# A change to a kernel

A Trainium2 kernel in Tile. Each change is traced through the code before it is run; then its result is given, and at the end why.

## The inputs

From the reference program:

~~~python
kernel_name = 'mk_macaron_d2_jaxref_r8_cc1d8a'
~~~

The reference program's inputs, by name, type and shape:

~~~text
L0_attn_in_features: float32 [8, 512, 128]
L0_attn_W_q: float32 [128, 128]
L0_attn_W_k: float32 [128, 128]
L0_attn_W_v: float32 [128, 128]
L0_attn_W_o: float32 [128, 128]
L0_ffn_router_w: float32 [128, 8]
L0_ffn_router_b: float32 [8]
L0_ffn_W1: float32 [8, 128, 512]
L0_ffn_b1: float32 [8, 512]
L0_ffn_W2: float32 [8, 512, 128]
L0_ffn_b2: float32 [8, 128]
L1_attn_rms_mix_w: float32 [128]
L1_attn_rms_ffn_w: float32 [128]
L1_attn_Wg: float32 [128, 128]
L1_attn_bg: float32 [128]
L1_attn_Wv: float32 [128, 128]
L1_attn_bv: float32 [128]
L1_attn_Wd: float32 [128, 128]
L1_attn_bd: float32 [128]
L1_attn_W_gate: float32 [384, 128]
L1_attn_W_up: float32 [384, 128]
L1_attn_W_out: float32 [128, 384]
L1_ffn_weight: float32 [128, 128]
L1_ffn_bias: float32 [128]
~~~

## The kernel

This version passes the check below. Parts that the changes do not touch are left out, as marked.

~~~python
# ... lines 1 to 4 stand in the diff
from concourse.bass import ts
from concourse._compat import with_exitstack
F32 = mybir.dt.float32
BF16 = mybir.dt.bfloat16
I32 = mybir.dt.int32
AF = mybir.ActivationFunctionType
ALU = mybir.AluOpType
AX = mybir.AxisListType
PSUM = bass.MemoryType.PSUM
P = 128
S = 512
NT = S // P
NE = 8
NFC = 4
NH, DK = 16, 8
NR = 4
# ... lines 21 to 33 stand in the diff
C_TILE = C_TRI + P
C_RESET = {}
C_MASK = C_TILE + NTX * NE
for n in SIZES:
    C_RESET[n] = C_MASK
    C_MASK += NE * n * NT
C_HEAD = C_MASK + NR
C_ALL = C_HEAD + 2 * NR
V_MIX, V_FFN, V_BG, V_BV, V_BD = range(5)
def weave(*streams):
    live = [[g, n, 0] for g, n in streams]
    while live:
        s = min(live, key=lambda v: v[2] / v[1])
        try:
            next(s[0])
            s[2] += 1
        except StopIteration:
            live.remove(s)
@with_exitstack
def kernel_body(
# ... lines 54 to 67 left out
    consts_bf: bass.AP,
    out: bass.AP,
):
    nc = tc.nc
    nb = x.shape[1] // S
    assert nb == 8
    scale = 1.0 / float(DK) ** 0.5
    cpool = ctx.enter_context(tc.tile_pool(name="const", bufs=1))
    xpool = ctx.enter_context(tc.tile_pool(name="xs", bufs=1))
    wk = ctx.enter_context(tc.tile_pool(name="wk", bufs=2))
# ... lines 78 to 84 stand in the diff
        xt = xpool.tile([P, NT, P], F32, tag=f"x{b}", name=f"x{b}")
        X.append(xt)
    def load_x(b):
        nc.sync.dma_start(
            out=X[b], in_=x[:, ts(b, S)].rearrange("p (t d) -> p t d", t=NT)
        )
    def const(name, ap, dtype=F32, eng=None):
# ... lines 92 to 151 stand in the diff
        tp = psum_row(f"tp_{name}")
        for t in range(NT):
            nc.tensor.transpose(tp[:, ts(t, P)], src[:, t, :], ident)
        return tp
    def power(v, eps, name):
        rs = small.tile([P, NT], F32, tag="rs", name=f"rs_{name}")
        nc.vector.tensor_scalar_add(rs, v, eps)
        nc.gpsimd.tensor_tensor(rs, rs, mhalf, ALU.pow)
        return rs
    def moments(src, name):
        st = small.tile([P, NT, nc.vector.BN_STATS_DIM], F32, tag="bst", name=f"st_{name}")
        mv = small.tile([P, NT, nc.vector.BN_AGGR_DIM], F32, tag="bmv", name=f"mv_{name}")
        for t in range(NT):
            nc.vector.bn_stats(out=st[:, t, :], in_=src[:, t, :])
        for t in range(NT):
            nc.vector.bn_aggr(out=mv[:, t, :], in_=st[:, t, :])
        return mv
    def normed(src, mv, rs, name, tag="u", bufs=2):
        u = wk.tile([P, NT, P], F32, tag=tag, name=f"{tag}_{name}", bufs=bufs)
        for t in range(NT):
            nc.vector.tensor_scalar(
                u[:, t, :], src[:, t, :], mv[:, t, 0:1], rs[:, t : t + 1],
                ALU.subtract, ALU.mult,
            )
        return u
    def layernorm(b, name, **kw):
# ... lines 178 to 186 stand in the diff
            nc.scalar.activation(ut, tp, AF.Copy, scale=scale)
        return ut
    def bcast(t, n):
        return t.unsqueeze(2).to_broadcast([P, t.shape[1], n])
    def first_of_max(l, name):
        GT = l.shape[1]
        rank = expert_rank[:, 0:GT, :]
        m = rt.tile([P, GT], F32, tag="rt_m", name=f"m_{name}")
        nc.vector.tensor_reduce(m, l, AX.X, ALU.max)
        k = rt.tile([P, GT, NE], F32, tag="rt_k", name=f"k_{name}", bufs=1)
# ... lines 197 to 203 left out
    def data_from(ins, others):
        for o in others:
            tc.add_manual_dep(
                ins.ins, o.ins.name,
                mybir.DependencyInfo(mybir.DependencyClass.Sync, mybir.DependencyReason.DATA),
                reason="rows",
            )
    def unordered(ins, key):
        tc.declare_no_dep(ins.ins, group=key, reason="rows of their own")
# ... lines 213 to 218 stand in the diff
        GT, NTL = len(bs) * NT, tiles_of(len(bs))
        restart = cst[:, C_RESET[len(bs)] : C_RESET[len(bs)] + NE * GT]
# ... lines 221 to 227 stand in the diff
            lp = psum_row(f"lp_{s}_{b}")
            for t in range(NT):
                nc.tensor.matmul(lp[:, ts(t, NE)], ut[:, ts(t, P)], rw_s, start=True, stop=True)
            nc.vector.tensor_tensor(
                lg[:, ts(n, NT), :], lp[:, 0 : NT * NE].rearrange("p (t e) -> p t e", e=NE),
                rb_s.unsqueeze(1).to_broadcast([P, NT, NE]), ALU.add,
            )
            us.append(u)
            yield
# ... lines 237 to 247 left out
        nc.tensor.matmul(in_tile, before, by_expert, start=True, stop=True)
# ... lines 249 to 258 left out
        big = 1.5 * 2.0**23
# ... lines 260 to 265 left out
        base = rt.tile([P, NE], F32, tag="rt_ba", name=f"base_{name}")
# ... lines 267 to 275 left out
        at = rt.tile([P, 2, GT], I32, tag="rt_at", name=f"at_{name}", bufs=2)
# ... lines 277 to 290 left out
        g1 = rt.tile([P, 2, GT], F32, tag="rt_g1", name=f"g1_{name}", bufs=2)
# ... lines 292 to 297 left out
        for n in range(len(bs)):
            for k in range(2):
                for t in range(NT):
                    i = n * NT + t
                    ins = nc.gpsimd.indirect_dma_start(
# ... lines 303 to 305 left out
                        bounds_check=NTL * TW - 1, oob_is_err=False,
                    )
                    scattered.append(unordered(ins, f"out{name}"))
                yield
        groups[s, g] = dict(at=at, gates=g1, eid=eid, scattered=scattered, stored=[])
    def moe_tiles(s, g):
        NTL = tiles_of(len(GROUPS[s][g]))
        state = groups[s, g]
        T = {}
# ... lines 315 to 321 stand in the diff
            xs = wk.tile([P, 2, P], F32, tag="xs", name=f"xs_{name}", bufs=4)
            ins = nc.sync.dma_start(
                out=xs, in_=rows_in[g][ts(i, TW), :].rearrange("(h p) c -> p h c", p=P)
            )
            data_from(ins, state["scattered"])
            T[i] = dict(wx=wx, xs=xs, name=name)
        def rows_turned(i):
            t = T[i]
            xp = psum_row(f"xp_{t['name']}")
            for h in range(2):
                nc.tensor.transpose(xp[:, ts(h, P)], t["xs"][:, h, :], ident)
            t["xt"] = wk.tile([P, TW], F32, tag="xt", name=f"xt_{t['name']}", bufs=3)
            nc.vector.tensor_copy(t["xt"], xp[:, 0:TW])
# ... lines 335 to 376 stand in the diff
        for i in range(3):
# ... lines 378 to 394 stand in the diff
        at, gates = state["at"], state["gates"]
        NTL = tiles_of(len(GROUPS[s][g]))
        for n, b in enumerate(GROUPS[s][g]):
            ys = []
            for k in range(2):
                y = wk.tile([P, NT, P], F32, tag=f"y{k}", name=f"y{k}_{s}_{b}")
                for t in range(NT):
                    i = n * NT + t
                    ins = nc.gpsimd.indirect_dma_start(
                        out=y[:, t, :], out_offset=None,
                        in_=rows_out[g][0 : NTL * TW, :],
                        in_offset=bass.IndirectOffsetOnAxis(ap=at[:, k, i : i + 1], axis=0),
                        bounds_check=NTL * TW - 1, oob_is_err=False,
                    )
                    data_from(ins, state["stored"])
                ys.append(y)
                yield
            for k in range(2):
                for t in range(NT):
                    i = n * NT + t
                    nc.vector.scalar_tensor_tensor(
# ... lines 416 to 438 stand in the diff
            k = roped(b, ut, wk_t, wks_t, "k")
            yield
            q = roped(b, ut, wq_t, wqs_t, "q")
            yield
            vp = psum_row(f"vp_{b}")
            for t in range(NT):
                nc.tensor.matmul(
                    vp[:, ts(t, P)], ut[:, ts(t, P)], wv_t, start=True, stop=True
# ... lines 447 to 453 stand in the diff
            b, r = units[n]
            qm = wk.tile([P, S], F32, tag="qm", name=f"qm_{b}_{r}", bufs=3)
            nc.scalar.activation(qm, Q[b]["q"], AF.Copy, scale=cst[:, C_MASK + r : C_MASK + r + 1])
            ka = wk.tile([P, S], F32, tag="ka", name=f"ka_{b}_{r}", bufs=3)
            c = C_HEAD + 2 * r
            nc.gpsimd.tensor_scalar(
# ... lines 460 to 490 stand in the diff
            st = turned(nstat[r], f"st_{b}_{r}")
# ... lines 492 to 529 stand in the diff
            hd5 = Q[b]["hd"].rearrange("p t (j r d) -> p t j r d", j=4, r=NR)
            nc.vector.tensor_tensor(
                hd5[:, :, :, r, :], av4[:, :, :, 0:DK],
                rd.to_broadcast([P, NT, 4, DK]), ALU.mult,
# ... lines 534 to 541 stand in the diff
                    y[:, ts(t, P)], ht[:, ts(t, P)], wo_t, start=True, stop=True
                )
# ... lines 544 to 601 stand in the diff
        sc = small.tile([P, 16], F32, tag="q_sc", name=f"sc_{name}")[:, 0:g]
        nc.vector.tensor_scalar(sc, am, 1.0 / 7.5, 1e-30, ALU.mult, ALU.max)
        rs = small.tile([P, 16], F32, tag="q_rs", name=f"rs_{name}")[:, 0:g]
        nc.vector.reciprocal(rs, sc)
        nsc = small.tile([P, 16], F32, tag="q_ns", name=f"nsc_{name}")[:, 0:g]
        nc.vector.tensor_scalar_mul(nsc, sc, -1.0)
        def work(k, dtype=F32):
            t = wk.tile([P, 16, FB], dtype, tag=f"a{k}", name=f"q{k}_{name}")
            return t[:, 0:g, :]
        def along(t):
            return t.unsqueeze(2).to_broadcast([P, g, FB])
        y = work(0)
        nc.gpsimd.tensor_tensor(y, src, along(rs), ALU.mult)
        iz, iv = work(1, I32), work(2, I32)
        nc.vector.tensor_scalar(
            iz, y.bitcast(I32), 0x7F800000, 0x7F800000, ALU.bitwise_xor, ALU.bitwise_and
# ... lines 618 to 632 stand in the diff
        wd = quantized(wq8_s.rearrange("p (g k) -> p g k", k=FB), P // FB, "w")
        wdp = psum_row("wdp")
        nc.tensor.transpose(wdp[:, 0:P], wd.rearrange("p g k -> p (g k)"), ident)
# ... lines 636 to 642 stand in the diff
        yield
# ... lines 644 to 649 stand in the diff
        xb = X[b].rearrange("p t d -> p (t d)")
        nc.vector.scalar_tensor_tensor(xb, yp, 0.5, xb, ALU.mult, ALU.add)
        yield
    def vec(i):
        return vec_s[:, i : i + 1]
# ... lines 655 to 717 stand in the diff
        yield from mix(b)
        yield from fp6(b, 5)
        nc.sync.dma_start(
# ... lines 721 to 732 stand in the diff
                except StopIteration:
# ... lines 734 to 758 stand in the diff
    pos = np.minimum(np.arange(S), 255).astype(np.float32)
    theta = np.float32(10000.0) ** (-2.0 * np.arange(DK // 2, dtype=np.float32) / np.float32(DK))
    ang = pos[None, :] * theta.astype(np.float32)[:, None]
    p = np.arange(P)
    pair = (p % DK) // 2
    c = np.zeros((P, C_ALL), np.float32)
    sign = np.where(p % 2 == 0, -1, 1)[:, None]
    rope = np.concatenate([np.cos(ang)[pair], np.sin(ang)[pair] * sign], axis=1)
# ... lines 767 to 769 left out
    for n, at in C_RESET.items():
# ... lines 771 to 781 left out
def kernel(**inputs):
    import numpy as np
    import concourse.bacc as bacc
    from concourse.bass_utils import run_bass_kernel_spmd
    a = {k: np.asarray(v) for k, v in inputs.items()}
    x = a["L0_attn_in_features"]
    nb = x.shape[0]
    swap = np.arange(P) ^ 1
    wq, wk, wv, wo = (a[f"L0_attn_W_{n}"] for n in "qkvo")
    c, rope, cbf = _constants()
    vecs = ["L1_attn_rms_mix_w", "L1_attn_rms_ffn_w", "L1_attn_bg", "L1_attn_bv", "L1_attn_bd"]
# ... lines 793 to 801 stand in the diff
        "rw": a["L0_ffn_router_w"],
        "rb": a["L0_ffn_router_b"],
        "wattn": np.concatenate([wq.T, wq[swap].T, wk.T, wk[swap].T, wv.T, wo.T], axis=1),
        "wmix": np.concatenate([a[n].T for n in mix], axis=1),
        "wout": a["L1_attn_W_out"].T.reshape(NGF, P, P).transpose(1, 0, 2),
        "vecs": np.stack([a[n] for n in vecs], axis=1),
        "bq": a["L1_ffn_bias"],
        "wq8": a["L1_ffn_weight"],
        "consts": c,
        "rope": rope,
# ... lines 812 to 815 left out
    for name, v in given.items():
# ... lines 817 to 819 left out
        args.append(nc.dram_tensor(f"in_{name}", v.shape, dt, kind="ExternalInput").ap())
    args.append(nc.dram_tensor("out_x", (P, nb * S), F32, kind="ExternalOutput").ap())
# ... lines 822 to 826 left out
~~~

## The check

Each version is built for the chip and then run in the instruction-level simulator with its race detector on. The run must end, and the outputs must be finite and agree with the reference within bounds. A version can fail by a data race, a semaphore race, a deadlock, NaN or inf, wrong values, a read of memory that it has not written, or a refusal by the build. The simulator fills memory that was never written with NaN and refuses most reads of bytes that still belong to an earlier tile. Tile gives a tile its slot at its first write; tiles of one tag take their slots in the order in which the code first writes them, while other ready work may be reordered; a deadlock over slots is found when the kernel is built.

## Change 1, to the kernel above

~~~diff
--- before.py
+++ after.py
@@ -1,4 +1,5 @@
 from contextlib import ExitStack
+from itertools import islice
 import concourse.bass as bass
 import concourse.tile as tile
 from concourse import mybir
@@ -21,13 +22,15 @@
 FB = 32
 NGF = 3
 TW = 256
-GROUPS = {0: [[0, 1], [2, 3, 4, 5, 6, 7]], 2: [[0, 1, 2, 3], [4, 5, 6, 7]]}
+GROUPS = {0: [[0, 1, 2], [3, 4, 5, 6, 7]], 2: [[0, 1, 2, 3, 4], [5, 6, 7]]}
 SIZES = sorted({len(g) for gs in GROUPS.values() for g in gs})
 GTX = SIZES[-1] * NT
 def tiles_of(n):
     return 2 * n * S // TW + NE - 1
 NTX = tiles_of(SIZES[-1])
-E_W1, E_W2, E_B1, E_B2, E_ALL = 0, NFC * P, 2 * NFC * P, 2 * NFC * P + NFC, 2 * NFC * P + 8
+E_W1, E_W2, E_B2, E_B1 = 0, NFC * P, 2 * NFC * P, 2 * NFC * P + P
+E_ALL = E_B1 + NFC
+NWIDE = 10
 C_ID = 0
 C_WT = C_ID + P
 C_TRI = C_WT + GTX * NE
@@ -78,7 +81,7 @@
     small = ctx.enter_context(tc.tile_pool(name="small", bufs=4))
     rt = ctx.enter_context(tc.tile_pool(name="rt", bufs=2))
     dram = ctx.enter_context(tc.tile_pool(name="dram", bufs=1, space=bass.MemoryType.DRAM))
-    p_big = ctx.enter_context(tc.tile_pool(name="p_big", bufs=3, space=PSUM))
+    p_ps = ctx.enter_context(tc.tile_pool(name="p_ps", bufs=6, space=PSUM))
     p_sm = ctx.enter_context(tc.tile_pool(name="p_sm", bufs=2, space=PSUM))
     X = []
     for b in range(nb):
@@ -92,60 +95,79 @@
         t = cpool.tile(list(ap.shape), dtype, tag=name, name=name)
         (eng or nc.sync).dma_start(out=t, in_=ap)
         return t
+    ctx.enter_context(tc.manual_schedule())
     load_x(0)
     cst = const("cst", consts)
     load_x(1)
     rw_s = const("rw_s", rw)
     rb_s = cpool.tile([P, NE], F32, tag="rb_s", name="rb_s")
     nc.sync.dma_start(out=rb_s, in_=rb.partition_broadcast(P))
+    load_x(2)
     ident = cst[:, C_ID : C_ID + P]
     expert_rank = cst[:, C_WT : C_WT + GTX * NE].rearrange("p (t e) -> p t e", e=NE)
     before = cst[:, C_TRI : C_TRI + P]
     tile_no = cst[:, C_TILE : C_TILE + NTX * NE].rearrange("p (i e) -> p i e", e=NE)
     mhalf = cpool.tile([P, NT], F32, tag="mhalf", name="mhalf")
     nc.gpsimd.memset(mhalf, -0.5)
+    zero = cpool.tile([P, P], F32, tag="zero", name="zero")
+    nc.gpsimd.memset(zero, 0.0)
     ones = cpool.tile([P, P], F32, tag="ones", name="ones")
     nc.gpsimd.memset(ones, 1.0)
-    zero = cpool.tile([P, P], F32, tag="zero", name="zero")
-    nc.gpsimd.memset(zero, 0.0)
     rows_in, rows_out = [], []
     for g in range(2):
         n = max(tiles_of(len(gs[g])) for gs in GROUPS.values()) * TW
-        t = dram.tile([n, P], F32, tag=f"rows_in{g}", name=f"rows_in{g}")
+        rows_in.append(dram.tile([n, P], F32, tag=f"rows_in{g}", name=f"rows_in{g}"))
+        rows_out.append(dram.tile([n, P], F32, tag=f"rows_out{g}", name=f"rows_out{g}"))
+    def clear_rows(g):
+        n = rows_in[g].shape[0]
         nc.sync.dma_start(
-            out=t.rearrange("(n p) c -> p n c", p=P),
+            out=rows_in[g].rearrange("(n p) c -> p n c", p=P),
             in_=zero.unsqueeze(1).to_broadcast([P, n // P, P]),
         )
-        rows_in.append(t)
-        t = dram.tile([n, P], F32, tag=f"rows_out{g}", name=f"rows_out{g}")
-        rows_out.append(t)
-        if g == 0:
-            for b in range(2, nb):
-                load_x(b)
+    clear_rows(0)
+    for b in range(3, nb):
+        load_x(b)
+    def const_tile(name, ap, dtype=F32):
+        return cpool.tile(list(ap.shape), dtype, tag=name, name=name)
+    rest_of_consts = {}
+    for name, ap, dtype in (
+        ("rope", rope, F32), ("wattn", wattn, F32), ("cbf", consts_bf, BF16),
+        ("vec", vecs, F32), ("wq8", wq8, F32), ("wmix", wmix, F32), ("wout", wout, F32),
+    ):
+        rest_of_consts[name] = (const_tile(f"{name}_s", ap, dtype), ap)
+    rope_s, wattn_s, cbf, vec_s, wq8_s, wmix_s, wout_s = (t for t, _ in rest_of_consts.values())
+    half_bq = cpool.tile([P, P], F32, tag="half_bq", name="half_bq")
+    half_vec = cpool.tile([P, 2], F32, tag="half_vec", name="half_vec")
+    def load_rest():
+        clear_rows(1)
+        for t, ap in rest_of_consts.values():
+            nc.sync.dma_start(out=t, in_=ap)
+        nc.sync.dma_start(out=half_bq, in_=bq.partition_broadcast(P))
     nstat, vpad = [], []
+    for r in range(NR):
+        nstat.append(cpool.tile([P, NT, P], F32, tag=f"nstat{r}", name=f"nstat{r}"))
+    for k in range(2):
+        vpad.append(cpool.tile([P, NT * NH, 32], F32, tag=f"vpad{k}", name=f"vpad{k}"))
     def clear_for_attention():
-        for r in range(NR):
-            t = cpool.tile([P, NT, P], F32, tag=f"nstat{r}", name=f"nstat{r}")
-            tc.keep_in_program_order(nc.gpsimd.memset(t, 0.0))
-            nstat.append(t)
-        for k in range(2):
-            t = cpool.tile([P, NT * NH, 32], F32, tag=f"vpad{k}", name=f"vpad{k}")
-            tc.keep_in_program_order(nc.gpsimd.memset(t, 0.0))
-            tc.keep_in_program_order(nc.gpsimd.memset(t[:, :, DK : DK + 1], 1.0))
-            vpad.append(t)
-    rope_s = const("rope_s", rope)
-    cbf = const("cbf", consts_bf, BF16)
-    wattn_s = const("wattn_s", wattn)
-    vec_s = const("vec_s", vecs)
-    wq8_s = const("wq8_s", wq8)
-    wmix_s = const("wmix_s", wmix)
-    wout_s = const("wout_s", wout)
-    half_bq = cpool.tile([P, P], F32, tag="half_bq", name="half_bq")
-    nc.sync.dma_start(out=half_bq, in_=bq.partition_broadcast(P))
-    nc.gpsimd.tensor_scalar_mul(half_bq, half_bq, 0.5)
+        for t in nstat:
+            nc.gpsimd.memset(t, 0.0)
+            yield
+        for t in vpad:
+            nc.gpsimd.memset(t, 0.0)
+            yield
+            nc.gpsimd.memset(t[:, :, DK : DK + 1], 1.0)
+            yield
+        nc.gpsimd.tensor_scalar_mul(half_bq, half_bq, 0.5)
+        nc.gpsimd.tensor_scalar_mul(half_vec[:, 0:1], vec_s[:, V_BG : V_BG + 1], 0.5)
+        nc.gpsimd.tensor_scalar_mul(half_vec[:, 1:2], vec_s[:, V_BD : V_BD + 1], 0.5)
+        yield
     cos, sin = rope_s[:, 0:S], rope_s[:, S : 2 * S]
     ident_bf, neg_nm = cbf[:, 0:P], cbf[:, P : 2 * P]
     wq_t, wqs_t, wk_t, wks_t, wv_t, wo_t = (wattn_s[:, ts(i, P)] for i in range(6))
+    def bank(name):
+        return p_ps.tile([P, S], F32, tag="ps", name=name)
+    def wide(name, dtype=F32):
+        return wk.tile([P, E_ALL], dtype, tag="wide", name=name, bufs=NWIDE)
     def psum_row(name):
         return p_sm.tile([P, S], F32, tag="sm", name=name)
     def turned(src, name):
@@ -178,9 +200,19 @@
         mv = moments(X[b], name)
         rs = power(mv[:, :, 1], 1e-5, name)
         return normed(X[b], mv, rs, name, **kw)
-    def by_feature(src, name, scale=None):
+    def normed_act(src, mv, rs, name, tag="u"):
+        nb_ = small.tile([P, NT], F32, tag="nbias", name=f"nb_{tag}_{name}")
+        nc.vector.scalar_tensor_tensor(nb_, mv[:, :, 0], -1.0, rs, ALU.mult, ALU.mult)
+        u = wk.tile([P, NT, P], F32, tag=tag, name=f"{tag}_{name}", bufs={"um": 5, "u": 2, "xn": 4}[tag])
+        for t in range(NT):
+            nc.scalar.activation(
+                u[:, t, :], src[:, t, :], AF.Identity,
+                scale=rs[:, t : t + 1], bias=nb_[:, t : t + 1],
+            )
+        return u
+    def by_feature(src, name, scale=None, tag="uT"):
         tp = turned(src, name)
-        ut = wk.tile([P, S], F32, tag="uT", name=f"uT_{name}")
+        ut = wk.tile([P, S], F32, tag=tag, name=f"uT_{name}")
         if scale is None:
             nc.scalar.copy(ut, tp)
         else:
@@ -213,6 +245,7 @@
         tc.add_to_no_dep_group(key, ins.ins)
         return ins
     groups = {}
+    done = set()
     def moe_front(s, g):
         name = f"{s}_{g}"
         bs = GROUPS[s][g]
@@ -221,7 +254,12 @@
         lg = rt.tile([P, GT, NE], F32, tag="rt_l", name=f"lg_{name}")
         us = []
         for n, b in enumerate(bs):
-            u = layernorm(b, f"{s}_{b}", tag="um", bufs=6)
+            while s > 0 and (s - 1, b) not in done:
+                yield
+            mv = moments(X[b], f"{s}_{b}")
+            rs = power(mv[:, :, 1], 1e-5, f"{s}_{b}")
+            yield
+            u = normed_act(X[b], mv, rs, f"{s}_{b}", tag="um")
             yield
             ut = by_feature(u, f"{s}_{b}")
             yield
@@ -315,7 +353,7 @@
         def load(i):
             name = f"{s}_{g}_{i}"
             e = nc.sync.value_load(state["eid"][0:1, i : i + 1], min_val=0, max_val=NE - 1)
-            wx = wk.tile([P, E_ALL], F32, tag="wx", name=f"wx_{name}", bufs=5)
+            wx = wide(f"wx_{name}")
             nc.sync.dma_start(
                 out=wx, in_=wexp[bass.ds(e, 1), :, :].rearrange("o p c -> p (o c)")
             )
@@ -335,42 +373,40 @@
         def first(i):
             t = T[i]
             wx = t["wx"]
-            hp = p_big.tile([P, NFC, TW], F32, tag="big", name=f"hp_{t['name']}")
-            hs = wk.tile([P, NFC, TW], F32, tag="hs", name=f"hs_{t['name']}", bufs=2)
-            for fc in range(NFC):
-                nc.tensor.matmul(
-                    hp[:, fc, :], wx[:, E_W1 + fc * P : E_W1 + (fc + 1) * P], t["xt"],
-                    start=True, stop=True,
-                )
-            for fc in range(NFC):
-                bias = wx[:, E_B1 + fc : E_B1 + fc + 1]
-                if fc % 2 == 0:
-                    nc.scalar.activation(hs[:, fc, :], hp[:, fc, :], AF.Relu, bias=bias)
-                else:
-                    nc.vector.tensor_scalar(
-                        hs[:, fc, :], hp[:, fc, :], bias, 0.0, ALU.add, ALU.max
+            hs = wide(f"hs_{t['name']}")[:, 0 : NFC * TW].rearrange("p (f n) -> p f n", f=NFC)
+            for half in range(2):
+                hp = bank(f"hp{half}_{t['name']}").rearrange("p (f n) -> p f n", f=2)
+                for k in range(2):
+                    fc = 2 * half + k
+                    nc.tensor.matmul(
+                        hp[:, k, :], wx[:, E_W1 + fc * P : E_W1 + (fc + 1) * P], t["xt"],
+                        start=True, stop=True,
                     )
+                for k in range(2):
+                    fc = 2 * half + k
+                    bias = wx[:, E_B1 + fc : E_B1 + fc + 1]
+                    if fc < 3:
+                        nc.scalar.activation(hs[:, fc, :], hp[:, k, :], AF.Relu, bias=bias)
+                    else:
+                        nc.vector.tensor_scalar(
+                            hs[:, fc, :], hp[:, k, :], bias, 0.0, ALU.add, ALU.max
+                        )
             t["hs"] = hs
         def second(i):
-            t = T[i]
+            t = T.pop(i)
             wx = t["wx"]
-            yp = p_big.tile([P, NFC, TW], F32, tag="big", name=f"yp_{t['name']}")
-            for fc in range(NFC):
-                nc.tensor.matmul(
-                    yp[:, 0, :], wx[:, E_W2 + fc * P : E_W2 + (fc + 1) * P],
-                    t["hs"][:, fc, :], start=(fc == 0), stop=(fc == NFC - 1),
-                )
-            t["yb"] = wk.tile([P, TW], F32, tag="yb", name=f"yb_{t['name']}", bufs=3)
-            nc.scalar.activation(
-                t["yb"], yp[:, 0, :], AF.Identity, bias=wx[:, E_B2 : E_B2 + 1]
-            )
-        def back(i):
-            t = T.pop(i)
-            yt = psum_row(f"yt_{t['name']}")
+            yp = bank(f"yp_{t['name']}")[:, 0:TW].rearrange("p (h d) -> p h d", h=2)
             for h in range(2):
-                nc.tensor.transpose(yt[:, ts(h, P)], t["yb"][:, ts(h, P)], ident)
+                for fc in range(NFC):
+                    nc.tensor.matmul(
+                        yp[:, h, :], t["hs"][:, fc, ts(h, P)],
+                        wx[:, E_W2 + fc * P : E_W2 + (fc + 1) * P],
+                        start=(fc == 0), stop=(fc == NFC - 1),
+                    )
             yo = wk.tile([P, 2, P], F32, tag="yo", name=f"yo_{t['name']}", bufs=3)
-            nc.vector.tensor_copy(yo, yt[:, 0:TW].rearrange("p (h d) -> p h d", h=2))
+            nc.vector.tensor_tensor(
+                yo, yp, wx[:, E_B2:E_B1].unsqueeze(1).to_broadcast([P, 2, P]), ALU.add
+            )
             state["stored"].append(nc.sync.dma_start(
                 out=rows_out[g][ts(i, TW), :].rearrange("(h p) c -> p h c", p=P), in_=yo
             ))
@@ -378,17 +414,15 @@
             load(i)
         rows_turned(0)
         yield
-        for i in range(NTL + 2):
+        for i in range(NTL + 1):
+            if i < NTL:
+                first(i)
+            if i + 1 < NTL:
+                rows_turned(i + 1)
+            if i >= 1:
+                second(i - 1)
             if i + 3 < NTL:
                 load(i + 3)
-            if i < NTL:
-                first(i)
-            if 0 <= i - 2:
-                back(i - 2)
-            if i + 1 < NTL:
-                rows_turned(i + 1)
-            if 0 <= i - 1 < NTL:
-                second(i - 1)
             yield
     def moe_combine(s, g):
         state = groups.pop((s, g))
@@ -416,23 +450,30 @@
                         X[b][:, t, :], ys[k][:, t, :], gates[:, k, i : i + 1], X[b][:, t, :],
                         ALU.mult, ALU.add,
                     )
+            done.add((s, b))
             yield
     def attention(bs, s):
         units = [(b, r) for b in bs for r in range(NR)]
+        N = len(units)
+        PIECES_A = [[(3, 0)], [(2, 0), (0, 3 * P)], [(1, 0)]]
+        PIECES_C = [[(0, 0)], [(1, 0), (3, 3 * P)], [(2, 0)]]
         Q = {}
         U = {}
         def roped(b, ut, w_a, w_b, n):
-            pa = p_big.tile([P, 2, S], F32, tag="big", name=f"pp_{n}_{b}")
-            nc.tensor.matmul(pa[:, 0, :], w_a, ut, start=True, stop=True)
-            nc.tensor.matmul(pa[:, 1, :], w_b, ut, start=True, stop=True)
-            ta = wk.tile([P, S], F32, tag=f"a{4 if n == 'q' else 5}", name=f"ta_{n}_{b}")
-            nc.vector.tensor_tensor(ta, pa[:, 0, :], cos, ALU.mult)
-            tb = wk.tile([P, S], F32, tag="a0", name=f"tb_{n}_{b}")
-            nc.vector.tensor_tensor(tb, pa[:, 1, :], sin, ALU.mult)
+            pa, pb = bank(f"pa_{n}_{b}"), bank(f"pb_{n}_{b}")
+            nc.tensor.matmul(pa, w_a, ut, start=True, stop=True)
+            nc.tensor.matmul(pb, w_b, ut, start=True, stop=True)
+            ta = wk.tile([P, S], F32, tag=f"a{0 if n == 'q' else 1}", name=f"ta_{n}_{b}")
+            nc.vector.tensor_tensor(ta, pa, cos, ALU.mult)
+            tb = wk.tile([P, S], F32, tag="a2", name=f"tb_{n}_{b}")
+            nc.vector.tensor_tensor(tb, pb, sin, ALU.mult)
             nc.gpsimd.tensor_tensor(ta, ta, tb, ALU.add)
             return ta
         def pre(b):
-            u = layernorm(b, f"{s}_{b}")
+            mv = moments(X[b], f"{s}_{b}")
+            rs = power(mv[:, :, 1], 1e-5, f"{s}_{b}")
+            yield
+            u = normed_act(X[b], mv, rs, f"{s}_{b}", tag="u")
             yield
             ut = by_feature(u, f"{s}_{b}")
             yield
@@ -447,7 +488,7 @@
                 )
             v = vpad[b % 2]
             nc.scalar.copy(v[:, :, 0:DK], vp.rearrange("p (a d) -> p a d", d=DK))
-            hd = wk.tile([P, NT, P], F32, tag="a2", name=f"hd_{b}")
+            hd = wk.tile([P, NT, P], F32, tag="a3", name=f"hd_{b}")
             Q[b] = dict(q=q, k=k, v=v, hd=hd)
             yield
         def masked(n):
@@ -460,31 +501,26 @@
                 ka, Q[b]["k"], cst[:, c : c + 1], cst[:, c + 1 : c + 2], ALU.mult, ALU.add
             )
             U[n] = dict(qm=qm, ka=ka, pms={})
-        def heads(name, stat, mov, m, lo, hi, stop):
-            pair = []
-            for jp in range(2):
-                sc = p_big.tile([P, 2, S], F32, tag="big", name=f"{name}_{jp}")
-                for k in range(2):
-                    rows = slice(32 * (2 * jp + k), 32 * (2 * jp + k) + 32)
-                    nc.tensor.matmul(
-                        sc[:, k, 0 : hi - lo], stat[rows, ts(m, P)], mov[rows, lo:hi],
-                        start=True, stop=stop,
-                    )
-                pair.append(sc)
-            return pair
-        def maxima(n, i):
+        def scores(sc, h, stat, mov, m, lo, hi, at, stop):
+            rows = slice(32 * h, 32 * h + 32)
+            nc.tensor.matmul(
+                sc[:, at : at + hi - lo], stat[rows, ts(m, P)], mov[rows, lo:hi],
+                start=True, stop=stop,
+            )
+        def maxima(n, p, h):
             b, r = units[n]
-            w = (i + 1) * P
-            pair = heads(f"sa_{b}_{r}_{i}", U[n]["qm"], Q[b]["k"], i, 0, w, False)
-            for sc in pair:
-                for k in range(2):
-                    nc.tensor.matmul(
-                        sc[:, k, w - P : w], ident_bf, neg_nm, start=False, stop=True
-                    )
-            for jp, sc in enumerate(pair):
-                at = 64 * jp + DK * ((r + 1) % NR)
+            sc = bank(f"sa_{b}_{r}_{p}_{h}")
+            c = 32 * h + DK * ((r + 1) % NR)
+            for i, at in PIECES_A[p]:
+                w = (i + 1) * P
+                scores(sc, h, U[n]["qm"], Q[b]["k"], i, 0, w, at, False)
+                nc.tensor.matmul(
+                    sc[:, at + w - P : at + w], ident_bf, neg_nm, start=False, stop=True
+                )
+            for i, at in PIECES_A[p]:
                 nc.vector.tensor_reduce(
-                    nstat[r][:, i, at : at + 33 : 32], sc[:, :, 0:w], AX.X, ALU.max, negate=True
+                    nstat[r][:, i, c : c + 1], sc[:, at : at + (i + 1) * P],
+                    AX.X, ALU.max, negate=True,
                 )
         def shifted(n):
             b, r = units[n]
@@ -492,38 +528,44 @@
             qa = wk.tile([P, S], F32, tag="qa", name=f"qa_{b}_{r}", bufs=3)
             nc.vector.tensor_tensor(qa, U[n]["qm"], st, ALU.add)
             U[n]["qa"] = qa
-        def weights(n, m):
+        def weights(n, p, h):
             b, r = units[n]
-            w = S - m * P
-            pair = heads(f"sb_{b}_{r}_{m}", U[n]["ka"], U[n]["qa"], m, m * P, S, True)
-            pms = []
-            for jp, sc in enumerate(pair):
-                pm = wk.tile([P, 2, S], F32, tag="pm", name=f"pm_{b}_{r}_{m}_{jp}", bufs=5)
-                nc.scalar.activation(pm[:, :, 0:w], sc[:, :, 0:w], AF.Exp, scale=scale)
-                nc.gpsimd.affine_select(
-                    out=pm[:, :, 0:P], in_=pm[:, :, 0:P], pattern=[[0, 2], [1, P]],
-                    compare_op=ALU.is_ge, fill=0.0, base=0, channel_multiplier=-1,
+            sc = bank(f"sb_{b}_{r}_{p}_{h}")
+            for m, at in PIECES_C[p]:
+                scores(sc, h, U[n]["ka"], U[n]["qa"], m, m * P, S, at, True)
+            pms = U[n]["pms"]
+            if (p, h // 2) not in pms:
+                pms[p, h // 2] = wide(f"pm_{b}_{r}_{p}_{h // 2}")[:, 0 : 2 * S].rearrange(
+                    "p (k n) -> p k n", k=2
                 )
-                pms.append(pm)
-            U[n]["pms"][m] = pms
-        def values(n, m):
+            pm = pms[p, h // 2]
+            w = S if p < 2 else 2 * P
+            nc.scalar.activation(pm[:, h % 2, 0:w], sc[:, 0:w], AF.Exp, scale=scale)
+            if h % 2 == 1:
+                for _, at in PIECES_C[p]:
+                    dg = pm[:, :, at : at + P]
+                    nc.gpsimd.affine_select(
+                        out=dg, in_=dg, pattern=[[0, 2], [1, P]],
+                        compare_op=ALU.is_ge, fill=0.0, base=0, channel_multiplier=-1,
+                    )
+        def values(n):
             b, r = units[n]
-            if m == 0:
-                U[n]["av"] = psum_row(f"av_{b}_{r}")
-            av, pms = U[n]["av"], U[n]["pms"].pop(m)
-            w = S - m * P
-            for j in range(4):
-                nc.tensor.matmul(
-                    av[32 * j : 32 * j + 32, m * P :],
-                    Q[b]["v"][:, m * NH + NR * j + r, :],
-                    pms[j // 2][:, j % 2, 0:w],
-                    start=(m == 0), stop=(m == NT - 1),
-                )
+            av = psum_row(f"av_{b}_{r}")
+            for p in range(3):
+                for m, at in PIECES_C[p]:
+                    for j in range(4):
+                        nc.tensor.matmul(
+                            av[32 * j : 32 * j + 32, m * P :],
+                            Q[b]["v"][:, m * NH + NR * j + r, :],
+                            U[n]["pms"][p, j // 2][:, j % 2, at : at + S - m * P],
+                            start=(m == 0), stop=(m == 2),
+                        )
+            avs = wk.tile([P, NT, P], F32, tag="a4", name=f"avs_{b}_{r}")
+            nc.scalar.copy(avs.rearrange("p t d -> p (t d)"), av)
+            U[n]["avs"] = avs
         def divided(n):
             b, r = units[n]
-            avs = wk.tile([P, NT, P], F32, tag="a1", name=f"avs_{b}_{r}")
-            nc.scalar.copy(avs.rearrange("p t d -> p (t d)"), U[n]["av"])
-            avt = turned(avs, f"avt_{b}_{r}")
+            avt = turned(U[n]["avs"], f"avt_{b}_{r}")
             av4 = avt.rearrange("p (t j d) -> p t j d", t=NT, j=4)
             rd = small.tile([P, NT, 4, 1], F32, tag="rd", name=f"rd_{b}_{r}")
             nc.vector.reciprocal(rd, av4[:, :, :, DK : DK + 1])
@@ -534,8 +576,9 @@
             )
             del U[n]
         def post(b):
-            ht = wk.tile([P, S], F32, tag="a3", name=f"ht_{b}")
+            ht = wk.tile([P, S], F32, tag="uT", name=f"ht_{b}")
             nc.scalar.copy(ht, turned(Q[b]["hd"], f"hd_{b}"))
+            yield
             y = psum_row(f"y_{b}")
             for t in range(NT):
                 nc.tensor.matmul(
@@ -544,58 +587,39 @@
             xb = X[b].rearrange("p t d -> p (t d)")
             nc.vector.tensor_tensor(xb, xb, y, ALU.add)
             del Q[b]
-        yield from pre(bs[0])
+            done.add((1, b))
+            yield
+        for _ in pre(bs[0]):
+            yield
         masked(0)
-        for i in range(NT):
-            maxima(0, i)
-            yield
-        shifted(0)
-        masked(1)
-        maxima(1, 0)
-        maxima(1, 1)
-        yield
-        N = len(units)
-        nxt = None
-        for n in range(N):
-            b, r = units[n]
-            if r == 0 and bs.index(b) + 1 < len(bs):
-                nxt = pre(bs[bs.index(b) + 1])
-            def ahead():
-                if nxt is not None:
-                    next(nxt, None)
-            weights(n, 0)
-            if n + 1 < N:
-                maxima(n + 1, 2)
-            if n > 0:
-                values(n - 1, NT - 1)
-                divided(n - 1)
-                if r == 0:
-                    post(units[n - 1][0])
-            ahead()
-            yield
-            weights(n, 1)
-            if n + 1 < N:
-                maxima(n + 1, 3)
-            values(n, 0)
-            yield
-            weights(n, 2)
-            if n + 1 < N:
-                shifted(n + 1)
-            if n + 2 < N:
-                masked(n + 2)
-                maxima(n + 2, 0)
-            values(n, 1)
-            ahead()
-            yield
-            weights(n, 3)
-            if n + 2 < N:
-                maxima(n + 2, 1)
-            values(n, 2)
-            yield
-        values(N - 1, NT - 1)
-        divided(N - 1)
-        post(bs[-1])
-        yield
+        side = []
+        for t in range(-4, 3 * N + 6):
+            if t >= 0 and t % 12 == 0 and t // 12 + 1 < len(bs):
+                side.append(pre(bs[t // 12 + 1]))
+            if (t + 6) % 3 == 0 and 0 < (t + 6) // 3 < N:
+                masked((t + 6) // 3)
+            a, c = t + 4, t
+            for h in range(4):
+                if a < 3 * N:
+                    maxima(a // 3, a % 3, h)
+                if 0 <= c < 3 * N:
+                    weights(c // 3, c % 3, (h + 2) % 4)
+                if h == 1:
+                    if (t + 1) % 3 == 0 and 0 <= (t + 1) // 3 < N:
+                        shifted((t + 1) // 3)
+                    if t >= 4 and (t - 4) % 3 == 0 and (t - 4) // 3 < N:
+                        divided((t - 4) // 3)
+            if t >= 3 and t % 3 == 0 and (t - 3) // 3 < N:
+                values((t - 3) // 3)
+            if t >= 14 and (t - 2) % 12 == 0:
+                side.append(post(bs[(t - 2) // 12 - 1]))
+            for g in list(side):
+                if next(g, side) is side:
+                    side.remove(g)
+            yield
+        for g in side:
+            for _ in g:
+                yield
     def quantized(src, g, name):
         am = small.tile([P, 16], F32, tag="q_am", name=f"am_{name}")[:, 0:g]
         nc.vector.tensor_reduce(am, src, AX.X, ALU.max, apply_absolute_value=True)
@@ -618,15 +642,15 @@
         )
         nc.vector.tensor_scalar(iz, iz, 0x40000000, 0x01000000, ALU.min, ALU.add)
         nc.vector.tensor_scalar(iv, iz, -1.0, 0x7F000000, ALU.mult, ALU.add)
-        z = work(3)
-        nc.vector.tensor_tensor(z, y, iz.bitcast(F32), ALU.mult)
-        r, d = work(4), work(5)
+        z = iz.bitcast(F32)
+        nc.vector.tensor_tensor(z, y, z, ALU.mult)
+        r = work(3)
         big = 1.5 * 2.0**23
         nc.vector.tensor_scalar(r, z, big, big, ALU.add, ALU.subtract)
-        nc.gpsimd.tensor_tensor(d, r, z, ALU.subtract)
-        nc.vector.scalar_tensor_tensor(r, d, 0.5, r, ALU.is_ge, ALU.subtract)
-        nc.vector.tensor_tensor(z, r, iv.bitcast(F32), ALU.mult)
-        nc.gpsimd.tensor_tensor(y, z, along(nsc), ALU.mult)
+        nc.gpsimd.tensor_tensor(z, r, z, ALU.subtract)
+        nc.vector.scalar_tensor_tensor(r, z, 0.5, r, ALU.is_ge, ALU.subtract)
+        nc.vector.tensor_tensor(r, r, iv.bitcast(F32), ALU.mult)
+        nc.gpsimd.tensor_tensor(y, r, along(nsc), ALU.mult)
         return y
     wd_t = cpool.tile([P, P], F32, tag="wd_t", name="wd_t")
     def fp6_weight():
@@ -636,7 +660,10 @@
         nc.scalar.copy(wd_t, wdp[:, 0:P])
     def fp6(b, s):
         name = f"{s}_{b}"
-        u = layernorm(b, name)
+        mv = moments(X[b], name)
+        rs = power(mv[:, :, 1], 1e-5, name)
+        yield
+        u = normed_act(X[b], mv, rs, name, tag="um")
         nc.gpsimd.tensor_tensor(
             X[b], X[b], half_bq.unsqueeze(1).to_broadcast([P, NT, P]), ALU.add
         )
@@ -644,6 +671,7 @@
         xd = quantized(u.rearrange("p t (g k) -> p (t g) k", k=FB), S // FB, name)
         yield
         xt = by_feature(xd.rearrange("p (t g) k -> p t (g k)", t=NT), f"xd_{name}")
+        yield
         yp = psum_row(f"yp_{name}")
         for t in range(NT):
             nc.tensor.matmul(yp[:, ts(t, P)], xt[:, ts(t, P)], wd_t, start=True, stop=True)
@@ -655,63 +683,68 @@
     def mix(b):
         mv = moments(X[b], f"m_{b}")
         rs = power(mv[:, :, 1], 1e-5, f"m_{b}")
-        u = normed(X[b], mv, rs, f"m_{b}")
+        yield
+        u = normed_act(X[b], mv, rs, f"m_{b}", tag="um")
         r2 = small.tile([P, NT], F32, tag="r2", name=f"r2_{b}")
         nc.vector.tensor_tensor(r2, rs, rs, ALU.mult)
         nc.vector.tensor_tensor(r2, r2, mv[:, :, 1], ALU.mult)
         rr = power(r2, 1e-6, f"ma_{b}")
         nc.vector.tensor_tensor(rr, rr, rs, ALU.mult)
-        xn = normed(X[b], mv, rr, f"m_{b}", tag="xn")
+        yield
+        xn = normed_act(X[b], mv, rr, f"m_{b}", tag="xn")
         yield
         xnt = by_feature(xn, f"xn_{b}", scale=vec(V_MIX))
         yield
-        def gate(i, func, bias, n):
+        def gate(i, bias, half, n):
             pg = psum_row(f"pg{n}_{b}")
             nc.tensor.matmul(pg, wmix_s[:, ts(i, P)], xnt, start=True, stop=True)
-            t = wk.tile([P, S], F32, tag=f"a{i}", name=f"gt{n}_{b}")
-            nc.scalar.activation(t, pg, func, bias=vec(bias))
+            t = wk.tile([P, S], F32, tag=("qm", "ka", "qa")[i], name=f"gt{n}_{b}", bufs=3)
+            nc.scalar.activation(t, pg, AF.Tanh, bias=bias, scale=half)
             return t
-        d = gate(2, AF.Sigmoid, V_BD, "d")
-        g = gate(0, AF.Sigmoid, V_BG, "g")
-        vv = gate(1, AF.Tanh, V_BV, "v")
-        nc.vector.tensor_scalar(d, d, 0.998, 0.001, ALU.mult, ALU.add)
-        nc.gpsimd.tensor_tensor(g, g, vv, ALU.mult)
-        h = wk.tile([P, NT, P], F32, tag="a3", name=f"scan_{b}")
+        d = gate(2, half_vec[:, 1:2], 0.5, "d")
+        g = gate(0, half_vec[:, 0:1], 0.5, "g")
+        yield
+        vv = gate(1, vec(V_BV), 1.0, "v")
+        nc.vector.tensor_scalar(d, d, 0.499, 0.5, ALU.mult, ALU.add)
+        nc.vector.scalar_tensor_tensor(g, g, 1.0, vv, ALU.add, ALU.mult)
+        h = wk.tile([P, NT, P], F32, tag="ka", name=f"scan_{b}", bufs=3)
         nc.vector.tensor_tensor_scan(
             h.rearrange("p t d -> p (t d)"), d, g, 0.0, ALU.mult, ALU.add
         )
         yield
         uf = u.rearrange("p t d -> p (t d)")
-        nc.vector.tensor_tensor(uf, uf, turned(h, f"h_{b}"), ALU.add)
+        nc.vector.scalar_tensor_tensor(uf, turned(h, f"h_{b}"), 0.5, uf, ALU.mult, ALU.add)
         nc.gpsimd.tensor_tensor(X[b], X[b], u, ALU.add)
         mv = moments(u, f"f_{b}")
         r2 = small.tile([P, NT], F32, tag="r2", name=f"r2f_{b}")
         nc.vector.tensor_tensor(r2, mv[:, :, 0], mv[:, :, 0], ALU.mult)
         nc.vector.tensor_tensor(r2, r2, mv[:, :, 1], ALU.add)
         rr = power(r2, 1e-6, f"mb_{b}")
-        xf = wk.tile([P, NT, P], F32, tag="xn", name=f"xf_{b}")
+        yield
+        xf = wk.tile([P, NT, P], F32, tag="xn", name=f"xf_{b}", bufs=4)
         nc.vector.tensor_tensor(xf, u, bcast(rr, P), ALU.mult)
         yield
-        xft = by_feature(xf, f"xf_{b}", scale=vec(V_FFN))
+        xft = by_feature(xf, f"xf_{b}", scale=vec(V_FFN), tag="u")
         yield
         sgs = []
         for f in range(NGF):
-            pg = p_big.tile([P, 2, S], F32, tag="big", name=f"gu_{b}_{f}")
-            nc.tensor.matmul(pg[:, 0, :], wmix_s[:, ts(3 + f, P)], xft, start=True, stop=True)
-            nc.tensor.matmul(pg[:, 1, :], wmix_s[:, ts(6 + f, P)], xft, start=True, stop=True)
-            sg = wk.tile([P, S], F32, tag=f"a{f}", name=f"silu_{b}_{f}")
-            nc.scalar.activation(sg, pg[:, 0, :], AF.Silu)
-            nc.vector.tensor_tensor(sg, sg, pg[:, 1, :], ALU.mult)
+            pg, pu = bank(f"gt_{b}_{f}"), bank(f"up_{b}_{f}")
+            nc.tensor.matmul(pg, wmix_s[:, ts(3 + f, P)], xft, start=True, stop=True)
+            nc.tensor.matmul(pu, wmix_s[:, ts(6 + f, P)], xft, start=True, stop=True)
+            sg = wk.tile([P, S], F32, tag=("qm", "ka", "qa")[f], name=f"silu_{b}_{f}", bufs=3)
+            nc.scalar.activation(sg, pg, AF.Silu)
+            nc.vector.tensor_tensor(sg, sg, pu, ALU.mult)
             sgs.append(sg)
             yield
         yo = psum_row(f"yo_{b}")
-        for f in range(NGF):
-            nc.tensor.matmul(yo, wout_s[:, f, :], sgs[f], start=(f == 0), stop=(f == NGF - 1))
-        ys = wk.tile([P, NT, P], F32, tag="a4", name=f"ys_{b}")
-        nc.scalar.copy(ys.rearrange("p t d -> p (t d)"), yo)
-        yield
+        for t in range(NT):
+            for f in range(NGF):
+                nc.tensor.matmul(
+                    yo[:, ts(t, P)], sgs[f][:, ts(t, P)], wout_s[:, f, :],
+                    start=(f == 0), stop=(f == NGF - 1),
+                )
         xb = X[b].rearrange("p t d -> p (t d)")
-        nc.vector.tensor_tensor(xb, xb, turned(ys, f"ys_{b}"), ALU.add)
+        nc.vector.tensor_tensor(xb, xb, yo, ALU.add)
         yield
     def tail(b):
         yield from fp6(b, 3)
@@ -721,12 +754,13 @@
             out=out[:, ts(b, S)].rearrange("p (t d) -> p t d", t=NT), in_=X[b]
         )
     def tails(bs):
-        pend = [tail(b) for b in bs]
+        pend = list(bs)
         live = []
-        step = 0
+        step = 6
         while pend or live:
-            if pend and len(live) < 2 and step % 8 == 0:
-                live.append(pend.pop(0))
+            if pend and len(live) < 4 and step >= 6 and (2, pend[0]) in done:
+                live.append(tail(pend.pop(0)))
+                step = 0
             for g in list(live):
                 try:
                     next(g)
@@ -734,25 +768,32 @@
                     live.remove(g)
             step += 1
             yield
+    def then(*gens):
+        for g in gens:
+            yield from g
     def front(s, g):
         return moe_front(s, g), 5 * len(GROUPS[s][g]) + 2
     def tiles(s, g):
         return moe_tiles(s, g), tiles_of(len(GROUPS[s][g])) + 3
     def comb(s, g):
         return moe_combine(s, g), 3 * len(GROUPS[s][g])
-    g0, g1 = GROUPS[2]
-    ATTN, TAIL = 16 * 4 + 10, 9 * 4
+    first_tiles = moe_tiles(0, 0)
     weave(front(0, 0))
-    clear_for_attention()
-    weave(tiles(0, 0), front(0, 1))
-    weave(tiles(0, 1), comb(0, 0))
-    weave((attention(g0, 1), ATTN), comb(0, 1))
+    next(first_tiles)
+    load_rest()
+    weave((first_tiles, 20), front(0, 1))
+    attend = attention(list(range(nb)), 1)
+    weave(
+        tiles(0, 1),
+        (then(moe_combine(0, 0), clear_for_attention(), islice(attend, 8)), 27),
+    )
     fp6_weight()
-    weave((attention(g1, 1), ATTN), (moe_front(2, 0), ATTN))
+    weave((islice(attend, 60), 60), comb(0, 1))
+    weave((attend, 52), (moe_front(2, 0), 52))
     weave(tiles(2, 0), front(2, 1))
-    weave(tiles(2, 1), comb(2, 0))
-    weave(comb(2, 1), (tails(g0), TAIL))
-    weave((tails(g1), 1))
+    rest = tails(GROUPS[2][0] + GROUPS[2][1])
+    weave(tiles(2, 1), (moe_combine(2, 0), 30), (islice(rest, 16), 16))
+    weave((moe_combine(2, 1), 12), (rest, 40))
 def _constants():
     import ml_dtypes
     import numpy as np
@@ -793,9 +834,9 @@
     mix = ["L1_attn_Wg", "L1_attn_Wv", "L1_attn_Wd", "L1_attn_W_gate", "L1_attn_W_up"]
     wexp = np.zeros((NE, P, E_ALL), np.float32)
     wexp[:, :, E_W1:E_W2] = a["L0_ffn_W1"]
-    wexp[:, :, E_W2:E_B1] = a["L0_ffn_W2"].reshape(NE, NFC, P, P).transpose(0, 2, 1, 3).reshape(NE, P, NFC * P)
-    wexp[:, :, E_B1:E_B2] = a["L0_ffn_b1"].reshape(NE, NFC, P).transpose(0, 2, 1)
-    wexp[:, :, E_B2] = a["L0_ffn_b2"]
+    wexp[:, :, E_W2:E_B2] = a["L0_ffn_W2"].reshape(NE, NFC, P, P).transpose(0, 2, 1, 3).reshape(NE, P, NFC * P)
+    wexp[:, :, E_B1:E_ALL] = a["L0_ffn_b1"].reshape(NE, NFC, P).transpose(0, 2, 1)
+    wexp[:, :, E_B2:E_B1] = a["L0_ffn_b2"][:, None, :]
     given = {
         "x": x.reshape(nb, NT, P, P).transpose(2, 0, 1, 3).reshape(P, nb * S),
         "wexp": wexp,
~~~

### Trace

1. The hunks in order.
 - Import of `islice`. `GROUPS` becomes 3+5 and 5+3. Expert record re-laid: `E_B2` 128 wide, `E_B1` last, `E_ALL` = 1156. `NWIDE = 10`.
 - PSUM: `p_ps`, 6 single-bank slots, replaces `p_big`. `manual_schedule` entered. Loads reordered; `clear_rows` and `load_rest` added, and `clear_for_attention` made a generator.
 - `normed_act` on ScalarE, with tags `um` 5, `u` 2, `xn` 4. `by_feature` gains `tag`. `done` set added.
 - Expert tiles: tag `wide` for wx and hs; the second product comes out token-major, so `back` goes.
 - Attention: per-head one-bank pieces, new loop over `t`, pm in `wide`.
 - `quantized` works in place. Extra yields in fp6 and mix; sigmoid through tanh; token-major output in mix. Up to four tails live. New weave order. Host packing.

2. Expert record. W1 is 0:512, W2 512:1024, b2 1024:1152, b1 1152:1156. The host fills `E_W2:E_B2` (512), `E_B1:E_ALL` (4) and `E_B2:E_B1` from `[:, None, :]`. In `second`, lhsT `hs[:, fc, ts(h,P)]` is [hidden, token] and the W2 slice is [hidden, d], so `yp[:, h, :]` is [token, d], matching the `(h p) c` store. The bias is a free-axis row, alike on all partitions. Correct.

3. PSUM. 6 + 2 one-bank slots make 8 banks. In `first`, two closed groups share a bank, one after the other. In `second`, h=0 finishes its four matmuls before h=1 starts, so the clearing of the bank's written bits by the second start costs nothing; the Trainium skill says only an open group loses its sum. The same closes `maxima` piece 1: i=2 fills 0:384 and gets its mask at 256:384, then i=0 starts at 384:512.

4. Row tiles. Two row tiles of one tiling mode into one bank and 32-partition quadrant at once are forbidden. Heads have their own `bank`, and within one the writers are row tile h and the full-height mask matmul, which occupies the same rows. No two disjoint row tiles share a bank.

5. `values`. Order is m = 0, 1, 3, 2; start only at m=0, covering all 512 columns of each 32-row quadrant; later ones add to `m*P:`. The pm slices are 512 at 0; 384 at 0 and 128 at 384; 256 at 0. Exp writes 512, 512 and 256 columns, so nothing unwritten is read. `affine_select` runs at odd h, after both halves (order 2, 3, 0, 1). Sound.

6. `wide` slots. Expert loop at trip i: wx i-1..i+2 and hs i-1, i, six; `second(i-1)` precedes `load(i+3)`. Attention: unit n holds six pm, and at t=3n+3 two of unit n+1 come before `values(n)`; eight of 10. Do the two users overlap? `islice(attend, 8)` is six yields of `pre` plus t=-4, -3; no weights before t=0. Later weaves mix attention only with combine and front. Ten suffice.

7. Attention timing. `masked(n)` at t=3n-6; `maxima` t=3n-4..3n-2; `shifted` 3n-1; `weights` 3n..3n+2; `values` 3n+3; `divided` 3n+4. ka(n) is last read at 3n+2 and `masked(n+3)` comes at 3n+3, so three slots hold. pre(1) steps at t=0..5 and sets Q[1] at t=5; `masked(4)` is at t=6. Tight but met. Last `divided(31)` at t=97, `post` of block 7 at t=98, range ends at 101. hd(b) ends at 14+12b, the next begins at 16+12b. vpad[b%2] is rewritten at 12b+17, after values at 12b+12.

8. X ordering. `pre(3)` runs at t=24, attention step 27 of 60, when combine(0,1) is near step 6 of 15 and block 3 finished at step 3. Block 4: step 39 against 6. Block 5: 51 against 9. Blocks 6 and 7 come after that weave. Layer 2 front spins on `(1, b)`, and attention advances in the same weave. Tails test `(2, pend[0]) in done`. All producers precede consumers.

9. `um`. A five-block front holds five tiles until scatter: exactly five slots. The earlier front's scatters are already traced, and tails begin after both layer 2 fronts. No sixth holder.

10. Tails' tags. One tail has steps 1–5 fp6, 6–18 mix, 19–23 fp6; starts are six apart, so steps j, j+6, j+12, j+18 coincide. `uT` has two slots: fp6 xt lives 4–5 and 22–23, xnt 9–11. At j=4, step 22 writes, xnt is live through 11, and step 4 asks for a third. Is that a deadlock? The ACT copy for step 4 waits for the step-23 matmul on TensorE, or for xnt's at 11. Step 23's matmul needs xt22 (copied earlier on ACT), wd_t and an `sm` slot. The `sm` order is tp22, pg d, pg g, tp4, yp23; yp23 takes pg g's slot, freed by a tanh that stands before the blocked copy on ACT. TensorE is not blocked ahead of it. So the wait resolves with each engine in order; only a global issue order would close a cycle, and `manual_schedule`'s body is not visible.

11. Other tags in tails: um three of five; rs at most three of four; a0 two of two (steps 3–4 and 21–22); `u` live 14–17, one; qm/ka/qa at most two of three. They fit. In the front(2,0) weave, uT has pre's ut, ht and front's ut: ht is t=62–63, the front's second ut about t=64; two live.

12. Arithmetic. 0.998σ+0.001 = 0.499·tanh+0.5. (1+tanh)·v is 2σv, the scan is linear from 0, and h is scaled by 0.5. half_vec column 0 is bg, 1 is bd, as `gate` uses them. `quantized`: r is taken from z before z becomes r-z, and iv from iz before iz is overwritten. `normed_act` bias is -mean·rs. `yo` is token-major, added straight into X. `c = 32h + DK*((r+1)%NR)` equals the old strided columns.

13. First writers. rope, wattn, cbf, vec, wq8 and half_bq are loaded by `load_rest` before any reader; half_vec and half_bq scaling, nstat and vpad come in `then` before attention. `zero` is memset before `clear_rows(0)`, and `clear_rows(1)` precedes front(0,1). rows_in has 27·256 rows, enough for both layers.

14. Operands and space. No GpSimd operand is PSUM; `scalar_tensor_tensor` with `turned(h)` has one PSUM input. In wk the new tags come to about 127 KiB against about 135 before; constants shrink. It fits.

15. Weighing. No definite fault was met. The riskiest access is the third `uT` tile in step 10, closed by the step-23 line `nc.tensor.matmul(yp[:, ts(t, P)], xt[:, ts(t, P)], wd_t, ...)`, which can run without the blocked copy. The residual risk is a slot deadlock at build. The forecast is a pass.

Verdict before the run: it passes the check (chance of passing: 77 in 100).

### Result

The version passed the check. It also gave the right result on a Trainium2 chip.

## Why change 1 passed

A near version deadlocked:

~~~text
DeadlockException: Deadlock detected!
Tile uT_xd_5_0_11498 (needed by I-11499, InstTensorCopy from kernel.py::217) is waiting for a slot of tag 'uT' of pool 'wk' (bufs=2); all of that tag's slots are held by uT_xf_1_11410, uT_xn_2_11461.
Tile pgg_2_11511 (needed by I-11512, InstMatmult from kernel.py::700) is waiting for a slot of tag 'sm' of pool 'p_sm' (bufs=2); all of that tag's slots are held by pgd_2_11507, tp_xd_5_0_11493.
If the tiles on a line above must be live at the same time, raise bufs= for their tag or give some of them another tag.
  line 863, in kernel: with tile.TileContext(nc) as tc:
~~~

From that version to this one:

~~~diff
--- before.py
+++ after.py
@@ -204,5 +204,5 @@
         nb_ = small.tile([P, NT], F32, tag="nbias", name=f"nb_{tag}_{name}")
         nc.vector.scalar_tensor_tensor(nb_, mv[:, :, 0], -1.0, rs, ALU.mult, ALU.mult)
-        u = wk.tile([P, NT, P], F32, tag=tag, name=f"{tag}_{name}", bufs=5 if tag == "um" else 4)
+        u = wk.tile([P, NT, P], F32, tag=tag, name=f"{tag}_{name}", bufs={"um": 5, "u": 2, "xn": 4}[tag])
         for t in range(NT):
             nc.scalar.activation(
@@ -211,7 +211,7 @@
             )
         return u
-    def by_feature(src, name, scale=None):
+    def by_feature(src, name, scale=None, tag="uT"):
         tp = turned(src, name)
-        ut = wk.tile([P, S], F32, tag="uT", name=f"uT_{name}")
+        ut = wk.tile([P, S], F32, tag=tag, name=f"uT_{name}")
         if scale is None:
             nc.scalar.copy(ut, tp)
@@ -474,5 +474,5 @@
             rs = power(mv[:, :, 1], 1e-5, f"{s}_{b}")
             yield
-            u = normed_act(X[b], mv, rs, f"{s}_{b}", tag="um")
+            u = normed_act(X[b], mv, rs, f"{s}_{b}", tag="u")
             yield
             ut = by_feature(u, f"{s}_{b}")
@@ -725,5 +725,5 @@
         nc.vector.tensor_tensor(xf, u, bcast(rr, P), ALU.mult)
         yield
-        xft = by_feature(xf, f"xf_{b}", scale=vec(V_FFN))
+        xft = by_feature(xf, f"xf_{b}", scale=vec(V_FFN), tag="u")
         yield
         sgs = []
~~~

The tightest place is tag `uT`, two slots, while four tails run six steps apart. When block 0 is at step 22, blocks 1, 2 and 3 are at 16, 10 and 4.

In the near version xft also took `uT`. It lived from step 14 to 17, and xnt from 9 to 11, so `uT_xf_1` and `uT_xn_2` held both slots when step 22 wanted `uT_xd_5_0`. The message names exactly these.

Its second line closes the cycle. `tp_xd_5_0` keeps one `sm` slot because the blocked copy is its reader. `pgd_2` keeps the other: its tanh comes after that copy in the code, on ScalarE, whose queue is a strict FIFO by the Trainium skill. That the build also kept this order is inferred from the message, since the body of `manual_schedule` is not printed. So the matmul into `pgg_2` cannot run, and the later matmuls that would release xnt and xft stand behind it.

`xft = by_feature(xf, f"xf_{b}", scale=vec(V_FFN), tag="u")` removes xft from `uT`. Block 0's xd then takes the second slot beside xnt. Block 3's xd at step 4 is still a third tile, but `yp` of step 23 can take the `sm` slot freed by pg g's tanh, which precedes the waiting copy; its matmuls release block 0's xd.

The deciding rule, that a tile waits while all slots of its tag are held, comes from the message.

The trace in hindsight. The forecast was right. Step 10 decided it: it found three tiles wanting two `uT` slots, listed the `sm` order tp22, pg d, pg g, tp4, yp23, and showed that the step-23 matmul frees one. Step 11 placed xft in `u`, live 14 to 17, one tile at a time, which is the line the near version lacked. Step 10 left open what `manual_schedule` does, since its body is not printed; the passing build settles that this third tile closes no cycle here.

To carry over. When several copies of a generator are interleaved at a fixed offset, line up their steps and count the live tiles of each shared tag; where a tile must wait, check that its releasing reader needs neither the blocked engine's later work nor a PSUM slot held by the blocked copy.
